# Layer norm, multi-head attention and a gated output projection

A Trainium2 kernel in raw Bass, and a series of changes to it. Each change is traced through the code, then its result is given.

The kernel runs in three phases whose SBUF stacks `pa`, `pc` and `pd` are opened one after the other on the same bytes, so buffers of different phases overlie each other. Phase A goes through eight chunks of 512 rows: DVE normalises, PE transposes and multiplies with weights split into high and low parts, ACT and DVE empty PSUM, and SP stores queries, keys, values, running sums and gates to DRAM. Attention goes through eight quads of four heads in 40 steps each, with the parity `qn % 2` choosing among the `Qs`, `Ks` and `Vs` buffers. The low halves of quad 0's queries and keys are loaded in chunk 2 and others of its loads are issued inside the last chunk of phase A, and the first loads of the output phase inside the last quad. Semaphores order the engines and their DMAs, and those in `credited` start from `START` = 8.

## The inputs

The reference program's inputs, by name, type and shape:

~~~text
L0_attn_x: float32 [2, 2048, 512]
L0_attn_Wq: float32 [512, 512]
L0_attn_Wk: float32 [512, 512]
L0_attn_Wv: float32 [512, 512]
L0_attn_Wo: float32 [512, 512]
L0_ffn_weight: float32 [512, 512]
L0_ffn_bias: float32 [512]
L0_ffn_ln_gamma: float32 [512]
L0_ffn_ln_beta: float32 [512]
~~~

## The kernel

This version passes the check below. Parts that the changes do not touch are left out, as marked.

~~~python
from contextlib import ExitStack
import concourse.bass as bass
from concourse import mybir
F32 = mybir.dt.float32
F32R = mybir.dt.float32r
BF16 = mybir.dt.bfloat16
F16 = mybir.dt.float16
ACT = mybir.ActivationFunctionType
ALU = mybir.AluOpType
AX = mybir.AxisListType
P = 128
B, T, D, H = 2, 2048, 512, 16
DH = D // H
KT = D // P
HQ = P // DH
NQ = H // HQ
NQUAD = B * NQ
CW = 512
NCH = T // CW
CT = CW // P
NT = T // P
SCALE = float(T) ** -0.5
EPS = 1e-5
BIG = 1e30
STACK = 3 * DH
MROW = STACK
NSTEP = sum(CT * c + CT for c in range(NCH))
STEPS = [(c, j) for c in range(NCH) for j in range(CT * c + CT)]
NPAIR = HQ // 2
START = 8
GROUPS = STEPS[::2]
NG = len(GROUPS)
FIRST = [GROUPS.index((c, 0)) for c in range(NCH)]
HALF = NT // 2
RING = 4
NBS = 3
NDIAG = NCH * CT
MXC = CT + 2
def max_banks():
    banks = []
    for h in range(HQ):
        for i in range(NT):
            for f in range((i + 1) // CT):
                banks.append(([(h, i, f * CW, CW)], slice(h, h + 1), slice(i * MXC + f, i * MXC + f + 1)))
    for i in range(NT):
        w = (i + 1) % CT * P
        if w:
            slot = i * MXC + (i + 1) // CT
            heads = max(1, CW // w)
            for h in range(0, HQ, heads):
                banks.append(([(h + x, i, (i + 1) // CT * CW, w) for x in range(heads)], slice(h, h + heads), slice(slot, slot + 1)))
    return banks
def diagonal(seg):
    h, tile, k0, w = seg
    return k0 + w == (tile + 1) * P
def quarter_of(bank):
    return bank[0][0][1] // CT
MAXB = sorted(max_banks(), key=quarter_of)
NMB = len(MAXB)
ENDS = [sum(quarter_of(bank) <= q for bank in MAXB) for q in range(NCH)]
NLOW = ENDS[1]
def width(s):
    c, j = STEPS[s]
    return CW - max(0, j - CT * c) * P
def on_diagonal(s):
    c, j = STEPS[s]
    return j >= CT * c
def diagonals_before(s):
    return sum(on_diagonal(i) for i in range(s))
def summed(gr, last):
    c, j = GROUPS[gr]
    return not (last and c > 0 and j >= CT * c)
def summed_before(gr, last):
    return sum(summed(g, last) for g in range(gr))
OWN_STEPS = 19
FIRST_STEPS = 8
TURN_LAG = 4
def step_time(s):
    return width(s) + P
OWN = NMB * sum(step_time(s) for s in range(OWN_STEPS)) // sum(step_time(s) for s in range(NSTEP))
UPFRONT = NMB - OWN
def max_order(banks):
    order, due = [], []
    for q, k in banks:
        order.append(("bank", q, k))
        if k + 1 in ENDS:
            due.append((len(order) + TURN_LAG, q, ENDS.index(k + 1)))
        if due and len(order) >= due[0][0]:
            order.append(("turn", *due.pop(0)[1:]))
    return order + [("turn", *d[1:]) for d in due]
def max_entries():
    early = max_order([(0, k) for k in range(NLOW)])
    pieces = [(0, 0, FIRST_STEPS, [(0, k) for k in range(NLOW, ENDS[2])]), (0, FIRST_STEPS, OWN_STEPS, [(0, k) for k in range(ENDS[2], NMB)])]
    for qn in range(NQUAD):
        if qn:
            pieces.append((qn, 0, OWN_STEPS, [(qn, k) for k in range(UPFRONT, NMB)]))
        pieces.append((qn, OWN_STEPS, NSTEP, [(qn + 1, k) for k in range(UPFRONT) if qn + 1 < NQUAD]))
    order = max_order([bank for piece in pieces for bank in piece[3]])
    shares, start = {}, 0
# ... lines 100 to 107 left out
            to = start + (upto - start) * past // whole
            shares[qn, s, h] = range(len(early) + k, len(early) + to)
            k = to
        start = upto
    return early + order, len(early), shares
ENTRIES, NEARLY, SHARES = max_entries()
def max_bank(n):
    return 1 + n % 2 if n < NEARLY else n % NBS
def used_before(n):
    held = [m for m in range(max(0, n - 2 * NBS), n) if max_bank(m) == max_bank(n)]
    return held[-1] if held else None
def banks_upto(n):
    return sum(e[0] == "bank" for e in ENTRIES[:n + 1])
def turns_upto(n):
    return sum(e[0] == "turn" for e in ENTRIES[:n + 1])
def max_share(qn, s, h):
    return SHARES.get((qn, s, h), [])
EARLY_CHUNKS = range(NCH - 1, 2 * NCH)
EARLY_SLOTS = 2 * CT
EARLY_SHARE = -(-NEARLY // len(EARLY_CHUNKS))
def early_share(n, slot):
    if n not in EARLY_CHUNKS or slot < 0:
        return []
    at = EARLY_CHUNKS.index(n) * EARLY_SHARE
    marks = [at + EARLY_SHARE * x // EARLY_SLOTS for x in (slot, slot + 1)]
    return range(min(marks[0], NEARLY), min(marks[1], NEARLY))
def early_slot(product, m):
    return {"queries": m - 2, "gate": 2 + m, "keys": 6 + m if m < 2 else -1}[product]
def build(nc, x, Wq, Wk, Wv, Wo, Wf, bias, gamma, beta, out):
    top = ExitStack()
    with top:
        def sem(name):
            return top.enter_context(nc.semaphore(name))
        def sbuf(stack, name, shape, dt):
            return stack.enter_context(nc.sbuf_tensor(name, shape, dt))
        def psum(stack, name, shape):
            return stack.enter_context(nc.psum_tensor(name, shape, F32))
        q_hi = nc.dram_tensor("q_hi", [B * D, T], F32).ap()
        q_lo = nc.dram_tensor("q_lo", [B * D, T], F32).ap()
        k_hi = nc.dram_tensor("k_hi", [B * D, T], F32).ap()
        k_lo = nc.dram_tensor("k_lo", [B * D, T], F32).ap()
        v_quad = nc.dram_tensor("v_quad", [NQUAD * P, NT * P], F32).ap()
        v_cum = nc.dram_tensor("v_cum", [B * D, T], F32).ap()
        m_rows = nc.dram_tensor("m_rows", [NQUAD * NCH * HQ, CW], F32).ap()
        gate = nc.dram_tensor("gate", [B * T, D], F32).ap()
        num_t = nc.dram_tensor("num_t", [B * D, T], F32).ap()
        l_rows = nc.dram_tensor("l_rows", [B * H, T], F32).ap()
        r_rows = nc.dram_tensor("r_rows", [B * H, T], F32).ap()
        ident = sbuf(top, "ident", [P, P], F32)
        ones = sbuf(top, "ones", [P, P], F32)
        pa = ExitStack()
        w_hi = [sbuf(pa, f"w_hi{i}", [P, KT, D], F32R) for i in range(3)]
        w_lo = [sbuf(pa, f"w_lo{i}", [P, KT, D], F32R) for i in range(3)]
        wf_t = sbuf(pa, "wf_t", [P, KT, D], F32R)
        ahead = sbuf(pa, "ahead", [P, 2 * P + 1], F32)
        xt = sbuf(pa, "xt", [P, CT, D], F32)
        xn = sbuf(pa, "xn", [P, CT, D], F32)
        xh = [sbuf(pa, "xh0", [P, KT, CW], F32R)]
        xl = [sbuf(pa, "xl0", [P, KT, CW], F32R)]
        yh = sbuf(pa, "yh", [P, KT, CW], F32R)
        yl = sbuf(pa, "yl", [P, KT, CW], F32R)
        xh.append(sbuf(pa, "xh1", [P, KT, CW], F32R))
        xl.append(sbuf(pa, "xl1", [P, KT, CW], F32R))
        st_hi = [sbuf(pa, f"st_hi{i}", [P, CW], F32R) for i in range(4)]
        st_lo = [sbuf(pa, f"st_lo{i}", [P, CW], F32R) for i in range(4)]
        vs = sbuf(pa, "vs", [P, CT, D], F32)
        cs = [sbuf(pa, f"cs{i}", [P, CW], F32) for i in range(NQ)]
        carry = sbuf(pa, "carry", [P, NQ], F32)
        zb = [sbuf(pa, f"zb{i}", [P, D], F32) for i in range(2)]
        gs = [sbuf(pa, f"gs{i}", [P, D], F32) for i in range(2)]
        bias_b = sbuf(pa, "bias_b", [P, D], F32)
        zeros = sbuf(pa, "zeros", [P, CW], F32)
        gam = sbuf(pa, "gam", [P, KT], F32)
        bet = sbuf(pa, "bet", [P, KT], F32)
        stats = sbuf(pa, "stats", [P, CT, 6], F32)
        mv = sbuf(pa, "mv", [P, CT, 2], F32)
        ve = [sbuf(pa, f"ve{i}", [P, CT], F32) for i in range(2)]
        rstd = sbuf(pa, "rstd", [P, CT], F32)
        vr = sbuf(pa, "vr", [P, CT], F32)
        r2 = [sbuf(pa, f"r2{i}", [P, CT], F32) for i in range(2)]
        mhalf = sbuf(pa, "mhalf", [P, CT], F32)
        wabs = sbuf(pa, "wabs", [P, 1], F32)
        wsc = sbuf(pa, "wsc", [P, 4], F32)
        w_stage = [sbuf(pa, f"w_stage{i}", [P, KT, D], F32) for i in range(4)]
        psT = [psum(pa, f"psT{i}", [P, CW]) for i in range(4)]
        psP = [psum(pa, f"psP{i}", [P, CW]) for i in range(4)]
        psW = psP[3]
        pa.close()
        pc = ExitStack()
        Pb = [sbuf(pc, f"Pb{i}", [P, HQ, CW], F32) for i in range(RING)]
        acc = [[sbuf(pc, f"acc{i}_{p}", [P, 2, CW], F32) for p in range(NPAIR)] for i in range(2)]
        cum = [sbuf(pc, f"cum{i}", [P, CW], F32) for i in range(2)]
        E = [sbuf(pc, f"E{i}", [P, CW], F32) for i in range(2)]
        later = sbuf(pc, "later", [P, CW], F16)
        tot = sbuf(pc, "tot", [P, 1], F32)
        halves = [sbuf(pc, f"half{i}", [P, HQ, T // 2], F32R) for i in range(2)]
        Vs = [sbuf(pc, f"Vs{i}", [P, NT, P], F32) for i in range(2)]
        halves += [sbuf(pc, f"half{i}", [P, HQ, T // 2], F32R) for i in range(2, 8)]
        Qs = [[halves[6], halves[0]], [halves[2], halves[4]]]
        Ks = [[halves[7], halves[1]], [halves[3], halves[5]]]
        negm = sbuf(pc, "negm", [P, CW], BF16)
        mx = sbuf(pc, "mx", [P, HQ * NT, MXC], F32)
        mtop = sbuf(pc, "mtop", [P, NCH, 2 * HQ * CT], F32)
        mrow = [sbuf(pc, f"mrow{c}", [2 * HQ * CT, P], F32R) for c in range(NCH)]
        psL = psum(pc, "psL", [P, CW])
        psM = [psum(pc, f"psM{i}", [P, CW]) for i in range(NBS)]
        psS = [psum(pc, f"psS{i}", [P, CW]) for i in range(NBS)]
        psO = psum(pc, "psO", [P, CW])
        pc.close()
        pd = ExitStack()
        xr = [sbuf(pd, f"xr{i}", [P, CT, D], F32) for i in range(2)]
        gr = [sbuf(pd, f"gr{i}", [P, CT, D], F32) for i in range(2)]
        oo = [sbuf(pd, f"oo{i}", [P, CT, D], F32) for i in range(2)]
        sg = [sbuf(pd, f"sg{i}", [P, D], F32) for i in range(2)]
        at_half = [sbuf(pd, "at_half", [P, 10 * P + 8], F32)]
        lr = sbuf(pd, "lr", [P, H * T // P], F32)
        wo_h = sbuf(pd, "wo_h", [P, KT, D], F32R)
        wo_l = sbuf(pd, "wo_l", [P, KT, D], F32R)
        ac = [sbuf(pd, "ac0", [P, KT, CW], F32)]
        rb = [sbuf(pd, "rb0", [P, KT, CW], F32)]
        at_half.append(sbuf(pd, "at_values", [P, 15 * 2 * P], F32))
        ac += [sbuf(pd, f"ac{i}", [P, KT, CW], F32) for i in range(2, NCH)]
        rb += [sbuf(pd, f"rb{i}", [P, KT, CW], F32) for i in range(2, NCH)]
        ah = [sbuf(pd, "ah1", [P, KT, CW], F32R)]
        al = [sbuf(pd, f"al{i}", [P, KT, CW], F32R) for i in range(2)]
        at_half.append(sbuf(pd, "at_other", [P, 9 * 2 * P], F32))
        ah.insert(0, sbuf(pd, "ah0", [P, KT, CW], F32R))
        ac.insert(1, sbuf(pd, "ac1", [P, KT, CW], F32))
        rb.insert(1, sbuf(pd, "rb1", [P, KT, CW], F32))
        wo_s = rb[1]
        psD = [psum(pd, f"psD{i}", [P, D]) for i in range(8)]
        pd.close()
        const_a = sem("const_a")
        bias_in = sem("bias_in")
        xt_in = sem("xt_in")
        xt_used = sem("xt_used")
        w_in = [sem(f"w_in{i}") for i in range(4)]
        whi_done = sem("whi_done")
        wlo_done = sem("wlo_done")
        wabs_done = sem("wabs_done")
        wtot_done = sem("wtot_done")
        wprep = sem("wprep")
        tern_done = sem("tern_done")
        wf_done = sem("wf_done")
        T_full = sem("T_full")
        V_full = sem("V_full")
        P_full = sem("P_full")
        ln_own = sem("ln_own")
        dve_waited = sem("dve_waited")
        ve_done = sem("ve_done")
        rstd_done = sem("rstd_done")
        vr_done = sem("vr_done")
        xh_done = sem("xh_done")
        xl_done = sem("xl_done")
        bet_done = sem("bet_done")
        betl_done = sem("betl_done")
        B_full = sem("B_full")
        bias_done = sem("bias_done")
        yh_done = sem("yh_done")
        yl_done = sem("yl_done")
        hi_done = sem("hi_done")
        lo_done = sem("lo_done")
        st_out = [sem(f"st_out{i}") for i in range(4)]
        vs_done = sem("vs_done")
        vs_out = sem("vs_out")
        cs_done = sem("cs_done")
        carry_done = sem("carry_done")
        cs_out = [sem(f"cs_out{i}") for i in range(NQ)]
        zb_done = sem("zb_done")
        gs_done = sem("gs_done")
        gs_out = [sem(f"gs_out{i}") for i in range(2)]
        const_c = sem("const_c")
        FOR_MAXIMA = 4
        ones_in = [[sem(f"ones_in{i}{half}") for half in range(2)] for i in range(2)]
        kq_low = [sem(f"kq_low{i}") for i in range(2)]
# ... lines 283 to 331 left out
        AT_GATE, AT_KEYS, AT_VALUES, NPU = NQ, NQ + CT, 2 * NQ + CT, 2 * NQ + 2 * CT
        NCHUNK = B * NCH
        last_step = [STEPS.index((c, CT * c + CT - 1)) for c in range(NCH)]
        credited = [mrow_done, P_full, yl_done, V_full, vs_out, gs_done, cs_done, zb_done, carry_done, ost_done, lst_done, L_full, pv_done, sum_done, sel_done, later_done, SE_done, NE_done, exp_done, mx_done, sub_done, oo_done, sg_done, E_done,
                    *st_out, *gs_out, *cs_out, *ost_out, *lst_out, *oo_out, mul_done, al_done, D_full]
        block = top.enter_context(nc.Block())
        def phase_a_over(eng):
            for s in range(4):
                eng.wait_ge(st_out[s], START + NCHUNK * 2 * 32)
            eng.wait_ge(vs_out, START + NCHUNK * NQ * 16)
            for m in range(NQ):
                eng.wait_ge(cs_out[m], START + NCHUNK * 16)
            for s in range(2):
                eng.wait_ge(gs_out[s], START + NCHUNK * (CT // 2) * 16)
            eng.wait_ge(carry_done, START + NCHUNK * NQ)
            eng.wait_ge(T_full, KT + NCHUNK * KT)
            eng.wait_ge(V_full, START + NCHUNK * NQ)
            eng.wait_ge(P_full, START + NCHUNK * NPU)
        def attention_over(eng):
            for s in range(2):
                eng.wait_ge(ost_out[s], START + NQUAD * NCH // 2 * 16)
                eng.wait_ge(lst_out[s], START + NQUAD * NCH // 2 * 16)
            eng.wait_ge(L_full, START + NQUAD * NCH)
            eng.wait_ge(NE_done, START + NQUAD * NCH)
            eng.wait_ge(ost_done, START + NQUAD * NCH)
        def quads(body):
            for qn in range(NQUAD):
                body(qn, qn % 2, qn < NQUAD - 1, qn > 0)
        def numerators(b, c):
            return num_t[bass.ds(b * D, D), c * CW:(c + 1) * CW].rearrange("(k p) w -> p k w", p=P)
        all_banks = [bank[:] for bank in psM] + [bank[:] for bank in psS]
        WIDE = STEPS.index((3, 0)) * HQ
        def score_bank(n, last):
            return all_banks[(n - WIDE) % len(all_banks)] if last and n >= WIDE else psS[n % NBS][:]
        def weights(s, h):
            c, j = STEPS[s]
            return Pb[s % RING][:, h, :] if j else acc[c % 2][h // 2][:, h % 2, :]
        def batches(eng, body):
            with eng.Fori(0, B - 1) as b:
                body(b, True)
            body(B - 1, False)
        def turned(m, k):
            return (KT if m else 0) + m * KT + k + 1
        def turn_bank(m, k):
            return psT[k % 2 if m else k]
        def chunks(body):
            for n in range(NCHUNK):
                body(n, n % NCH, n + 1 < NCHUNK)
        @block.sync
        def _(sp):
# ... lines 382 to 392 left out
            def load_x(n):
                sp.wait_ge(xt_used, n)
                sp.dma_start(xt[:], x_v[n]).then_inc(xt_in, 16)
            load_x(1)
            def load_half(qn, par, half):
                cols = slice(half * T // 2, (half + 1) * T // 2)
                def heads(a):
                    return a[bass.ds(qn * P, P), cols].rearrange("(h d) t -> d h t", d=DH)
                into = (kq_low, kq_high)[half][par]
                for g, (qa, ka) in enumerate(((q_hi, k_hi), (q_lo, k_hi), (q_hi, k_lo))):
                    rows = slice(g * DH, (g + 1) * DH)
                    sp.dma_start(Qs[par][half][rows].bitcast(F32), heads(qa)).then_inc(into, 16)
                    sp.dma_start(Ks[par][half][rows].bitcast(F32), heads(ka)).then_inc(into, 16)
            def load_ones(par, half):
                sp.dma_start(Ks[par][half][MROW:MROW + 1].bitcast(F32).rearrange("o h t -> o (h t)"),
                             ones[0:HQ * T // 2 // P, :]).then_inc(ones_in[par][half], 16)
            def load_values(qn, par):
                sp.dma_start(Vs[par][:], v_quad[bass.ds(qn * P, P), :].rearrange("p (j n) -> p j n", n=P)).then_inc(v_in[par], 16)
            def store_maxima(m, c):
                sp.wait_ge(mrow_done, START + NCH * m + c + 1)
                for h in range(HQ):
                    sp.dma_start(Qs[m % 2][c // 2][MROW:MROW + 1, h, c % 2 * CW:(c % 2 + 1) * CW].bitcast(F32),
                                 mrow[c][h * CT:(h + 1) * CT, :].bitcast(F32)).then_inc(mrow_in[c], 16)
                sp.dma_start(m_rows[bass.ds((NCH * m + c) * HQ, HQ), :].rearrange("h (i p) -> (h i) p", p=P),
                             mrow[c][HQ * CT:2 * HQ * CT, :].bitcast(F32)).then_inc(m0_out[c], 16)
            def load_chunk(m, c):
                i, cols = c % 2, slice(c * CW, (c + 1) * CW)
                sp.wait_ge(ost_out[i], START + (m * (NCH // 2) + c // 2) * 16)
                sp.dma_start(cum[i][:], v_cum[bass.ds(m * P, P), cols]).then_inc(cum_in[i], 16)
                if c == 0:
                    sp.wait_ge(sub_done, START + m * NCH)
                    sp.dma_start(tot[:], v_cum[bass.ds(m * P, P), T - 1:T],
                                 allow_slow_non_contiguous=True).then_inc(tot_in, 16)
                sp.wait_ge(lst_out[i], START + (m * (NCH // 2) + c // 2) * 16)
                sp.wait_ge(m0_out[c], (m + 1) * 16)
                for h in range(HQ):
                    sp.dma_start(E[i][h * DH:(h + 1) * DH, :],
                                 m_rows[bass.ds((NCH * m + c) * HQ + h, 1), :].broadcast_to([DH, CW])).then_inc(e_in[i], 16)
            def chunk(n, c, ahead):
                b, cols = n // NCH, slice(c * CW, (c + 1) * CW)
                def store_parts(k):
                    hi, lo = (q_hi, q_lo) if k < NQ else (k_hi, k_lo)
                    rows = bass.ds(b * D + (k % NQ) * P, P)
                    sp.wait_ge(hi_done, n * 2 * NQ + k + 1)
                    sp.dma_start(hi[rows, cols], st_hi[k % 4][:].bitcast(F32)).then_inc(st_out[k % 4], 16)
                    sp.wait_ge(lo_done, n * 2 * NQ + k + 1)
                    sp.dma_start(lo[rows, cols], st_lo[k % 4][:].bitcast(F32)).then_inc(st_out[k % 4], 16)
                for k in range(NQ):
                    store_parts(k)
                if n + 2 < NCHUNK:
                    load_x(n + 2)
                for j in range(CT):
                    sp.wait_ge(gs_done, START + n * CT + j + 1)
                    sp.dma_start(gate_t[n * CT + j], gs[j % 2][:]).then_inc(gs_out[j % 2], 16)
                for k in range(NQ, 2 * NQ):
                    store_parts(k)
                if n == EARLY_CHUNKS[0] - 1:
                    for k in range(4):
                        sp.wait_ge(st_out[k], START + 2 * 2 * 32)
                    sp.wait_ge(whi_done, 3)
                    sp.wait_ge(wlo_done, 3)
                    load_half(0, 0, 0)
                    load_ones(0, 0)
                if n == NCHUNK - 3:
                    store_maxima(0, 0)
                if n == NCHUNK - 1:
                    store_maxima(0, 1)
                    sp.wait_ge(P_full, START + n * NPU + AT_GATE + CT)
                    load_chunk(0, 0)
                    load_values(0, 0)
                    load_half(0, 0, 1)
                    load_ones(0, 1)
                    load_chunk(0, 1)
                sp.wait_ge(vs_done, (n + 1) * CT)
                for m in range(NQ):
                    sp.dma_start(v_quad[bass.ds(b * D + m * P, P), cols].rearrange("p (j n) -> p j n", n=P),
                                 vs[:, :, m * P:(m + 1) * P]).then_inc(vs_out, 16)
                for m in range(NQ):
                    sp.wait_ge(cs_done, START + n * NQ + m + 1)
                    sp.dma_start(v_cum[bass.ds(b * D + m * P, P), cols], cs[m][:]).then_inc(cs_out[m], 16)
            chunks(chunk)
            phase_a_over(sp)
            def store_chunk(qn, c):
                i, cols = c % 2, slice(c * CW, (c + 1) * CW)
                sp.wait_ge(ost_done, START + qn * NCH + c + 1).then_inc(sp_waited, 1)
                sp.dma_start(num_t[bass.ds(qn * P, P), cols], cum[i][:]).then_inc(ost_out[i], 16)
                sp.wait_ge(lst_done, START + qn * NCH + c + 1).then_inc(sp_waited, 1)
                sp.dma_start(l_rows[bass.ds(qn * HQ, HQ), cols], E[i][::DH, :]).then_inc(lst_out[i], 16)
            for half in range(2):
                load_half(1, 1, half)
                load_ones(1, half)
            load_values(1, 1)
            def denominators(b):
                sp.dma_start(lr[:], l_rows[bass.ds(b * H, H), :].rearrange("r (a w) -> (r a) w", w=H * T // P)).then_inc(lr_in, 16)
            def reciprocals(b):
                sp.wait_ge(lrec_done, b + 1)
                sp.dma_start(r_rows[bass.ds(b * H, H), :].rearrange("r (a w) -> (r a) w", w=H * T // P), lr[:]).then_inc(r_out, 16)
                sp.wait_ge(r_out, (b + 1) * 16)
            def spread(b, c):
                for k in range(KT):
                    for h in range(HQ):
                        sp.dma_start(rb[c][h * DH:(h + 1) * DH, k, :],
                                     r_rows[bass.ds(b * H + k * HQ + h, 1), c * CW:(c + 1) * CW].broadcast_to([DH, CW])).then_inc(r_in[c], 16)
            def quad(qn, par, more, follows):
                if not more:
                    sp.wait_ge(pv_done, START + (NQUAD - 1) * NSTEP)
                    for i in range(2):
                        sp.wait_ge(lst_out[i], START + NQ * NCH // 2 * 16)
                    denominators(0)
                    sp.dma_start(wo_s[:], w_o).then_inc(wo_in, 16)
                if follows:
                    store_chunk(qn - 1, NCH - 1)
                    load_chunk(qn, 1)
                    if more:
                        sp.wait_ge(pv_done, START + qn * NSTEP)
                        load_half(qn + 1, 1 - par, 1)
                        load_values(qn + 1, 1 - par)
                store_chunk(qn, 0)
                store_maxima(qn, 2)
                load_chunk(qn, 2)
                if not more:
                    reciprocals(0)
                    for i in range(2):
                        sp.wait_ge(ost_out[i], START + NQ * NCH // 2 * 16)
                        sp.dma_start(ac[i][:], numerators(0, i)).then_inc(ac_in[i], 16)
                store_chunk(qn, 1)
                store_maxima(qn, 3)
                load_chunk(qn, 3)
                if more:
                    store_maxima(qn + 1, 0)
                else:
                    spread(0, 0)
                store_chunk(qn, 2)
                if more:
                    load_chunk(qn + 1, 0)
                    store_maxima(qn + 1, 1)
                else:
                    sp.wait_ge(wo_done, 2)
                    spread(0, 1)
                if qn + 2 < NQUAD:
                    sp.wait_ge(pv_done, START + qn * NSTEP + STEPS.index((NCH - 1, NT // 2)))
                    load_half(qn + 2, par, 0)
            quads(quad)
            store_chunk(NQUAD - 1, NCH - 1)
# ... lines 537 to 555 left out
            for s in range(2):
                sp.wait_ge(oo_out[s], START + NCHUNK // 2 * 16)
        @block.gpsimd
        def _(pool):
# ... lines 560 to 567 left out
            def powers(n):
                for i, to in enumerate((rstd, r2[n % 2])):
                    pool.wait_ge(ve_done, 2 * n + i + 1)
                    g.tensor_tensor(to[:], ve[i][:], mhalf[:], ALU.pow).then_inc(rstd_done, 1)
            def weight_low(i):
                pool.wait_ge(whi_done, i + 1)
                g.tensor_tensor(w_lo[i][:], w_stage[i + 1][:], w_hi[i][:].bitcast(F32), ALU.subtract).then_inc(wlo_done, 1)
# ... lines 575 to 589 left out
            g.affine_select(out=masks_none, in_=masks_none, compare_op=ALU.is_gt, fill=-BIG, base=P - 1,
                            pattern=[[0, HQ]], channel_multiplier=-1).then_inc(const_c, 1)
            for n in range(2, NCHUNK):
                powers(n)
            def quad(qn, par, more, follows):
                exps = qn * NSTEP * HQ
                def select(s):
                    c, j = STEPS[s]
                    o = (j - CT * c) * P
                    for p in range(NPAIR):
                        pool.wait_ge(exp_done, START + exps + s * HQ + 2 * p + 2).then_inc(pool_waited, 1)
                        tile = (Pb[s % RING][:, 2 * p:2 * p + 2] if j else acc[c % 2][p])[:, :, o:o + P]
                        g.affine_select(out=tile, in_=tile, compare_op=ALU.is_ge, fill=0.0, base=0,
                                        pattern=[[0, 2], [1, P]], channel_multiplier=-1).then_inc(sel_done, 1)
# ... lines 604 to 647 left out
        def _(act):
            a = nc.scalar
            def weight_high(i):
                act.wait_ge(w_in[i + 1], 16)
                a.copy(w_hi[i][:], w_stage[i + 1][:]).then_inc(whi_done, 1)
            def x_high(m, k):
                act.wait_ge(T_full, turned(m, k))
                a.copy(xh[m % 2][:, k, :], turn_bank(m, k)[:]).then_inc(xh_done, 1)
            def y_high(m, k):
                a.activation(yh[:, k, :], turn_bank(m, k)[:], ACT.Identity, bias=zeros[:, 0:1], scale=gam[:, k:k + 1]).then_inc(yh_done, 1)
# ... lines 658 to 667 left out
            for k in range(KT):
                a.activation(xh[1][:, k, 0:P], zeros[:, 0:P], ACT.Identity, bias=bet[:, k:k + 1], scale=1.0).then_inc(bet_done, 1)
            for k in range(KT):
                act.wait_ge(T_full, KT + k + 1)
                a.copy(wf_t[:, k, :], psT[2 + k % 2][:]).then_inc(wf_done, 1)
            def max_rows(entries):
                for n in entries:
                    kind, m, c = ENTRIES[n]
                    if kind == "turn":
                        act.wait_ge(M_full, n + 1)
                        if m > 0:
                            act.wait_ge(mrow_in[c], m * HQ * 16)
                            act.wait_ge(m0_out[c], m * 16)
                        a.mul(mrow[c][:], all_banks[max_bank(n)][0:2 * HQ * CT, 0:P], -1.0).then_inc(mrow_done, 1)
            def chunk(n, c, ahead):
                def high(k):
                    act.wait_ge(P_full, START + n * NPU + (k if k < NQ else AT_KEYS + k - NQ) + 1)
                    act.wait_ge(st_out[k % 4], START + (n * 2 + k // 4) * 32)
                    a.copy(st_hi[k % 4][:], psP[k % 4][:]).then_inc(hi_done, 1)
# ... lines 687 to 694 left out
                for k in range(KT):
                    high(NQ + k)
                    max_rows(early_share(n, early_slot("keys", k)))
                    if ahead:
                        x_high(n + 1, k)
                        y_high(n + 1, k)
                act.wait_ge(vs_out, START + n * NQ * 16)
                act.wait_ge(V_full, START + n * NQ)
                for j in range(CT):
                    act.wait_ge(P_full, START + n * NPU + AT_VALUES + j + 1)
                    a.copy(vs[:, j, :], psP[j % 4][:]).then_inc(vs_done, 1)
            chunks(chunk)
# ... lines 707 to 737 left out
            def high(n, c):
                act.wait_ge(D_full, START + (n - 1) * CT)
                for k in range(KT):
                    act.wait_ge(mul_done, START + n * KT + k + 1)
                    a.copy(ah[c % 2][:, k, :], ac[c][:, k, :]).then_inc(ah_done, 1)
            def load_xg(n, c):
                act.dma_start(xr[c % 2][:], x_v[n]).then_inc(xg_in[c % 2], 16)
                act.dma_start(gr[c % 2][:], gate_v[n]).then_inc(xg_in[c % 2], 16)
# ... lines 746 to 765 left out
        def _(dve):
            v = nc.vector
            def moments(n):
                own = n * 2 * CT
                dve.wait_ge(xt_in, (n + 1) * 16)
                for j in range(CT):
                    v.bn_stats(stats[:, j, :], xt[:, j, :]).then_inc(ln_own, 1)
                dve.wait_ge(ln_own, own + CT).then_inc(dve_waited, 1)
                for j in range(CT):
                    v.bn_aggr(mv[:, j, :], stats[:, j, :]).then_inc(ln_own, 1)
                dve.wait_ge(ln_own, own + 2 * CT)
                v.tensor_scalar(ve[0][:], mv[:, :, 1], EPS, None, ALU.add).then_inc(ve_done, 1)
            def normal(n):
                dve.wait_ge(rstd_done, 2 * n + 1)
                if n:
                    dve.wait_ge(T_full, turned(n - 1, KT - 1))
                for j in range(CT):
                    ins = v.tensor_scalar(xn[:, j, :], xt[:, j, :], mv[:, j, 0:1], rstd[:, j:j + 1], ALU.subtract, ALU.mult)
                ins.then_inc(xt_used, 1)
                v.tensor_tensor(vr[:], mv[:, :, 1], rstd[:], ALU.mult).then_inc(vr_done, 1)
                dve.wait_ge(vr_done, 2 * n + 1)
                v.tensor_tensor(vr[:], vr[:], rstd[:], ALU.mult).then_inc(vr_done, 1)
                dve.wait_ge(vr_done, 2 * n + 2)
                v.tensor_scalar(ve[1][:], vr[:], EPS, None, ALU.add).then_inc(ve_done, 1)
            def x_low(m, k):
                dve.wait_ge(yh_done if m else xh_done, m * KT + k + 1)
                v.tensor_tensor(xl[m % 2][:, k, :], turn_bank(m, k)[:], xh[m % 2][:, k, :].bitcast(F32), ALU.subtract).then_inc(xl_done, 1)
            def y_low(m, k):
                dve.wait_ge(yh_done, m * KT + k + 1)
                v.scalar_tensor_tensor(out=yl[:, k, :], in0=turn_bank(m, k)[:], scalar=gam[:, k:k + 1], in1=yh[:, k, :].bitcast(F32),
                                       op0=ALU.mult, op1=ALU.subtract).then_inc(yl_done, 1)
# ... lines 797 to 816 left out
            for k in range(KT):
                dve.wait_ge(bet_done, k + 1)
                v.scalar_tensor_tensor(out=xl[1][:, k, 0:P], in0=ones[:], scalar=bet[:, k:k + 1], in1=xh[1][:, k, 0:P].bitcast(F32),
                                       op0=ALU.mult, op1=ALU.subtract).then_inc(betl_done, 1)
            def maxima(entries):
# ... lines 822 to 841 left out
            def row_maxima(m, c):
                dve.wait_ge(mx_done, START + m * NMB + ENDS[c])
                slots = mx[:].rearrange("p (h t) c -> p h t c", h=HQ)[:, :, c * CT:(c + 1) * CT, :]
                for i in range(2):
                    top = mtop[:, c, i * HQ * CT:(i + 1) * HQ * CT].rearrange("p (h t) -> p h t", h=HQ)
                    v.tensor_reduce(top, slots[:, :, :, 0:CT + 1 + i], AX.X, ALU.max).then_inc(mtop_done, 1)
            def chunk(n, c, ahead):
                def low(k):
                    dve.wait_ge(hi_done, n * 2 * NQ + k + 1)
                    v.tensor_tensor(st_lo[k % 4][:], psP[k % 4][:], st_hi[k % 4][:].bitcast(F32), ALU.subtract).then_inc(lo_done, 1)
                if n == EARLY_CHUNKS[0]:
                    dve.wait_ge(const_c, FOR_MAXIMA)
                if ahead:
                    moments(n + 1)
                low(0)
                low(1)
                if ahead:
                    normal(n + 1)
                low(2)
# ... lines 861 to 868 left out
                for j in range(CT):
                    dve.wait_ge(P_full, START + n * NPU + AT_GATE + j + 1)
                    dve.wait_ge(gs_done, START + n * CT + max(0, j - 1))
                    v.scalar_tensor_tensor(out=zb[j % 2][:], in0=psP[j % 4][:], scalar=r2[n % 2][:, j:j + 1], in1=bias_b[:],
                                           op0=ALU.mult, op1=ALU.add).then_inc(zb_done, 1)
                    maxima(early_share(n, early_slot("gate", j)))
                for k in range(KT):
                    low(NQ + k)
                    maxima(early_share(n, early_slot("keys", k)))
                    if ahead:
                        x_low(n + 1, k)
                        y_low(n + 1, k)
# ... lines 881 to 890 left out
            def reciprocals(b):
                dve.wait_ge(lr_in, (b + 1) * 16)
                v.reciprocal(lr[:], lr[:]).then_inc(lrec_done, 1)
            def numerators(qn, c):
                i, k = c % 2, qn * NCH + c
                dve.wait_ge(pv_done, START + qn * NSTEP + last_step[c] + 1)
                dve.wait_ge(SE_done, START + k + 1)
                v.tensor_tensor(cum[i][:], psO[:], cum[i][:], ALU.add).then_inc(ost_done, 1)
            def denominators(qn, c):
                i, k = c % 2, qn * NCH + c
                dve.wait_ge(L_full, START + k + 1)
                dve.wait_ge(NE_done, START + k + 1)
                v.tensor_tensor(E[i][:], psL[:], E[i][:], ALU.add).then_inc(lst_done, 1)
# ... lines 904 to 922 left out
            def low(n, c):
                for k in range(KT):
                    dve.wait_ge(ah_done, n * KT + k + 1)
                    v.tensor_tensor(al[c % 2][:, k, :], ac[c][:, k, :], ah[c % 2][:, k, :].bitcast(F32), ALU.subtract).then_inc(al_done, 1)
# ... lines 927 to 943 left out
        def _(pe):
            t = nc.tensor
            pe.wait_ge(const_a, 4)
            def transposes(bank, src, at, full):
                for j in range(CT):
                    ins = t.transpose(bank[:, j * P:(j + 1) * P], src[:, j, at * P:(at + 1) * P], ident[:])
                ins.then_inc(full, 1)
            def turn_x(m, k):
                pe.wait_ge(xt_used, m + 1)
                if m:
                    pe.wait_ge(cs_done, START + (m - 1) * NQ + min(k - 1, 0))
                    pe.wait_ge(yl_done, START + m * KT + k - 1)
                transposes(turn_bank(m, k), xn, k, T_full)
            def gate_weights():
# ... lines 958 to 965 left out
                pe.wait_ge(betl_done, KT)
                for i, part in enumerate((xh[1], xl[1])):
                    for k in range(KT):
                        ins = t.matmul(psT[2][:], part[:, k, 0:P], wf_t[:, k, :], start=(i + k == 0), stop=(i == 1 and k == KT - 1))
# ... lines 970 to 998 left out
            def early(n, slot):
                entries = early_share(n, slot)
                if entries:
                    pe.wait_ge(const_c, FOR_MAXIMA)
                    pe.wait_ge(cs_done, START + n * NQ)
                max_scores(entries)
            def chunk(n, c, ahead):
                X, XL = xh[n % 2], xl[n % 2]
                def product(bank, parts, weights=None):
                    for a, (left, right) in enumerate(parts):
                        if n == 0 and weights is not None and a != 1:
                            pe.wait_ge((whi_done, None, wlo_done)[a], weights + 1)
                        for k in range(KT):
                            ins = t.matmul(psP[bank][:], left(k), right(k), start=(a + k == 0),
                                           stop=(a == len(parts) - 1 and k == KT - 1))
                    ins.then_inc(P_full, 1)
                def part(src, cols=slice(None)):
                    return lambda k: src[:, k, cols]
# ... lines 1017 to 1031 left out
                for m in range(NQ):
# ... lines 1033 to 1035 left out
                    early(n, early_slot("keys", m))
                    if ahead:
                        turn_x(n + 1, m)
                for j in range(CT):
# ... lines 1040 to 1043 left out
                for m in range(NQ):
                    if m < 2:
                        pe.wait_ge(yl_done, START + min(n + 2, NCHUNK) * KT - 1 + m)
                    elif n:
                        pe.wait_ge(cs_done, START + (n - 1) * NQ + m + 1)
# ... lines 1049 to 1055 left out
            chunks(chunk)
            pe.wait_ge(vs_done, NCHUNK * CT)
            def scores(qn, par, s, h, last=False):
                c, j = STEPS[s]
# ... lines 1060 to 1078 left out
            def quad(qn, par, more, follows):
                V = Vs[par]
# ... lines 1081 to 1103 left out
                def row_sums(qn, c, final):
                    last = FIRST[c + 1] if c + 1 < NCH else NG
                    pe.wait_ge(sum_done, START + (qn * NG + summed_before(last, final)) * NPAIR)
                    for h in range(HQ):
                        ins = t.matmul(psL[h * DH:(h + 1) * DH, :], ones[:, 0:DH], acc[c % 2][h // 2][:, h % 2, :],
                                       start=False, stop=True, skip_group_check=True)
                    ins.then_inc(L_full, 1)
                def run(s, ahead, slots):
                    for h in range(HQ):
                        if ahead:
                            scores(*ahead, s, h, not more)
                        if slots is not None:
                            max_scores(max_share(qn, slots, h))
                run(1, (qn, par), None)
                if qn == 0:
                    pe.wait_ge(cs_done, START + NCHUNK * NQ)
                def ahead(s):
                    if s + 2 < NSTEP:
                        run(s + 2, (qn, par), s)
                    elif s + 2 > NSTEP and more:
                        run(0, (qn + 1, 1 - par), s)
                    else:
                        run(None, None, s)
                for gr, (c, j) in enumerate(GROUPS):
                    s = 2 * gr
                    ahead(s)
                    if on_diagonal(s):
                        ahead(s + 1)
                    values(s)
                    if j == 0 and (c > 0 or follows):
                        row_sums(*((qn, c - 1, not more) if c else (qn - 1, NCH - 1, False)))
                    if not on_diagonal(s):
                        ahead(s + 1)
                    values(s + 1)
                if not more:
# ... lines 1139 to 1161 left out
_INS = ["L0_attn_x", "L0_attn_Wq", "L0_attn_Wk", "L0_attn_Wv", "L0_attn_Wo", "L0_ffn_weight", "L0_ffn_bias",
        "L0_ffn_ln_gamma", "L0_ffn_ln_beta"]
def kernel(**inputs):
# ... lines 1165 to 1169 left out
    for name in _INS:
        a = np.ascontiguousarray(inputs[name])
        arrays[f"in_{name}"] = a
        args.append(nc.dram_tensor(f"in_{name}", a.shape, mybir.dt.from_np(a.dtype), kind="ExternalInput").ap())
    out = nc.dram_tensor("out_0", (B, T, D), F32, kind="ExternalOutput").ap()
# ... lines 1175 to 1178 left out
~~~

## The check

Each version is built for the chip and then run in the instruction-level simulator with its race detector on. The run must end, and the outputs must be finite and agree with the reference within bounds. A version can fail by a data race (a PSUM bank conflict among them), a semaphore race, a deadlock, NaN or inf, wrong values, a read of memory that it has not written, or a refusal by the build. The simulator fills memory that was never written with NaN and refuses most reads of bytes that still belong to an earlier tile.

## Change 1, to the kernel above

This one passes the check and is taken as given; some later changes start from it.

~~~diff
--- before.py
+++ after.py
@@ -159,15 +159,12 @@
         w_hi = [sbuf(pa, f"w_hi{i}", [P, KT, D], F32R) for i in range(3)]
         w_lo = [sbuf(pa, f"w_lo{i}", [P, KT, D], F32R) for i in range(3)]
         wf_t = sbuf(pa, "wf_t", [P, KT, D], F32R)
-        ahead = sbuf(pa, "ahead", [P, 2 * P + 1], F32)
         xt = sbuf(pa, "xt", [P, CT, D], F32)
         xn = sbuf(pa, "xn", [P, CT, D], F32)
-        xh = [sbuf(pa, "xh0", [P, KT, CW], F32R)]
-        xl = [sbuf(pa, "xl0", [P, KT, CW], F32R)]
+        xh = [sbuf(pa, f"xh{i}", [P, KT, CW], F32R) for i in range(2)]
+        xl = [sbuf(pa, f"xl{i}", [P, KT, CW], F32R) for i in range(2)]
         yh = sbuf(pa, "yh", [P, KT, CW], F32R)
         yl = sbuf(pa, "yl", [P, KT, CW], F32R)
-        xh.append(sbuf(pa, "xh1", [P, KT, CW], F32R))
-        xl.append(sbuf(pa, "xl1", [P, KT, CW], F32R))
         st_hi = [sbuf(pa, f"st_hi{i}", [P, CW], F32R) for i in range(4)]
         st_lo = [sbuf(pa, f"st_lo{i}", [P, CW], F32R) for i in range(4)]
         vs = sbuf(pa, "vs", [P, CT, D], F32)
@@ -225,7 +222,7 @@
         wo_l = sbuf(pd, "wo_l", [P, KT, D], F32R)
         ac = [sbuf(pd, "ac0", [P, KT, CW], F32)]
         rb = [sbuf(pd, "rb0", [P, KT, CW], F32)]
-        at_half.append(sbuf(pd, "at_values", [P, 15 * 2 * P], F32))
+        at_half.append(sbuf(pd, "at_values", [P, 7 * CW - 2 * P], F32))
         ac += [sbuf(pd, f"ac{i}", [P, KT, CW], F32) for i in range(2, NCH)]
         rb += [sbuf(pd, f"rb{i}", [P, KT, CW], F32) for i in range(2, NCH)]
         ah = [sbuf(pd, "ah1", [P, KT, CW], F32R)]
@@ -457,16 +454,17 @@
                     store_maxima(0, 0)
                 if n == NCHUNK - 1:
                     store_maxima(0, 1)
-                    sp.wait_ge(P_full, START + n * NPU + AT_GATE + CT)
-                    load_chunk(0, 0)
-                    load_values(0, 0)
-                    load_half(0, 0, 1)
-                    load_ones(0, 1)
-                    load_chunk(0, 1)
                 sp.wait_ge(vs_done, (n + 1) * CT)
                 for m in range(NQ):
                     sp.dma_start(v_quad[bass.ds(b * D + m * P, P), cols].rearrange("p (j n) -> p j n", n=P),
                                  vs[:, :, m * P:(m + 1) * P]).then_inc(vs_out, 16)
+                if n == NCHUNK - 1:
+                    sp.wait_ge(P_full, START + NCHUNK * NPU)
+                    load_values(0, 0)
+                    load_ones(0, 1)
+                    for c in range(2):
+                        load_chunk(0, c)
+                    load_half(0, 0, 1)
                 for m in range(NQ):
                     sp.wait_ge(cs_done, START + n * NQ + m + 1)
                     sp.dma_start(v_cum[bass.ds(b * D + m * P, P), cols], cs[m][:]).then_inc(cs_out[m], 16)
~~~

## Change 2, to the kernel above

~~~diff
--- before.py
+++ after.py
@@ -457,16 +457,17 @@
                     store_maxima(0, 0)
                 if n == NCHUNK - 1:
                     store_maxima(0, 1)
-                    sp.wait_ge(P_full, START + n * NPU + AT_GATE + CT)
-                    load_chunk(0, 0)
-                    load_values(0, 0)
-                    load_half(0, 0, 1)
-                    load_ones(0, 1)
-                    load_chunk(0, 1)
                 sp.wait_ge(vs_done, (n + 1) * CT)
                 for m in range(NQ):
                     sp.dma_start(v_quad[bass.ds(b * D + m * P, P), cols].rearrange("p (j n) -> p j n", n=P),
                                  vs[:, :, m * P:(m + 1) * P]).then_inc(vs_out, 16)
+                if n == NCHUNK - 1:
+                    sp.wait_ge(P_full, START + NCHUNK * NPU)
+                    load_values(0, 0)
+                    load_ones(0, 1)
+                    for c in range(2):
+                        load_chunk(0, c)
+                    load_half(0, 0, 1)
                 for m in range(NQ):
                     sp.wait_ge(cs_done, START + n * NQ + m + 1)
                     sp.dma_start(v_cum[bass.ds(b * D + m * P, P), cols], cs[m][:]).then_inc(cs_out[m], 16)
~~~

The change moves the last chunk's loads behind its `v_quad` stores, reorders them, and makes them wait for the final `P_full` count instead of the gate count. Two things are to be checked: whether `P_full` reaches `START + NCHUNK * NPU` without any store that SP issues after the wait, and whether the phase-A buffers under `cum`, `E`, `Vs[0]` and the loaded halves have no reader left then.

`vs_done` is raised by ACT's copies into `vs`, and each copy first waits `P_full, START + n * NPU + AT_VALUES + j + 1`. For n = 7 and j = 3 that is START + 112 + 12 + 4 = START + 128, the value of the new wait. SP has already waited for `vs_done` 32, so the new wait is met on arrival. `load_chunk(0, c)` asks `ost_out`, `lst_out` and `sub_done` only for their credit, and `m0_out[c]` for 16, which the two earlier `store_maxima` calls send. No later store is needed.

`cum` and `E` overlie `wf_t`, `halves[0]` overlies `xt` and `xn`, `halves[1]` overlies `xh[0]` and `xl[0]`, and `Vs[0]` overlies `yh`. `product` raises `P_full` on its last matmul, and the Trainium skill (TensorE: Matmul & The Clock Gate) says that matmuls complete in program order. So 128 counts close every product and the transposes of `xn` before them. `turn_x` waited `xt_used` 8, which ends DVE's reads of `xt`. In chunk 6 PE waited `yl_done` START + 32, which ends `x_low` and `y_low`. No reader is left.

Verdict: it passes the check.

Result: the version passed the check.

## Change 3, on top of change 1

~~~diff
--- before.py
+++ after.py
@@ -222,7 +222,7 @@
         wo_l = sbuf(pd, "wo_l", [P, KT, D], F32R)
         ac = [sbuf(pd, "ac0", [P, KT, CW], F32)]
         rb = [sbuf(pd, "rb0", [P, KT, CW], F32)]
-        at_half.append(sbuf(pd, "at_values", [P, 7 * CW - 2 * P], F32))
+        at_half.append(sbuf(pd, "at_values", [P, 15 * 2 * P], F32))
         ac += [sbuf(pd, f"ac{i}", [P, KT, CW], F32) for i in range(2, NCH)]
         rb += [sbuf(pd, f"rb{i}", [P, KT, CW], F32) for i in range(2, NCH)]
         ah = [sbuf(pd, "ah1", [P, KT, CW], F32R)]
~~~

The change lengthens `at_values` from `7 * CW - 2 * P` to `15 * 2 * P` floats, which moves every later output-phase buffer up by 2 KiB per partition. Two things are to be checked: whether `ac[1]` and `rb[1]`, filled during the last quad, cover only halves that quad does not read, and whether `ac[2]` and `ah[0]` are written only when the attention buffers beneath them are finished with.

The last quad is qn = 7 with par = 1, so its scores read `Qs[1]` and `Ks[1]`. With 3840 floats in `at_values`, `ac[1]` spans bytes 182304 to 190496 and `rb[1]` 190496 to 198688. `halves[6]` and `halves[7]`, which are `Qs[0][0]` and `Ks[0][0]`, span 173088 to 205856 and hold both. SP fills them behind `pv_done` START + 280, the end of quad 6, and PE finishes matmuls in order. `load_half(qn + 2, par, 0)` needs qn + 2 < 8, so quad 6 reloads neither. Both buffers cover only idle halves.

`ah[0]` spans 174112 to 182304. `Ks[1][1]` ends at 173088, so `ah[0]` lies inside `Qs[0][0]`, and it copies `ac[0]`, which SP loads behind the same `pv_done` wait. `ac[2]` starts at 107552, right at the end of `Vs[1]`, over `Qs[1][0]`. SP's quad loads `ac[i]` for `i in range(2)`, and after its quads comes `store_chunk(NQUAD - 1, NCH - 1)`. That waits `ost_done` START + 32, which DVE raises after `pv_done` START + 320. What SP sends to `ac[2]` behind it meets no reader of attention. The other moved buffers, `al` and `ah[1]` among them, get the addresses that they have in the kernel above, whose attention stack is the same and which passes.

Verdict: it passes the check.

Result: the version passed the check.

## Change 4, to the kernel above

~~~diff
--- before.py
+++ after.py
@@ -444,6 +444,12 @@
                 for j in range(CT):
                     sp.wait_ge(gs_done, START + n * CT + j + 1)
                     sp.dma_start(gate_t[n * CT + j], gs[j % 2][:]).then_inc(gs_out[j % 2], 16)
+                if n == NCHUNK - 1:
+                    sp.wait_ge(P_full, START + n * NPU + AT_GATE + CT)
+                    load_half(0, 0, 1)
+                    load_ones(0, 1)
+                    load_chunk(0, 0)
+                    load_values(0, 0)
                 for k in range(NQ, 2 * NQ):
                     store_parts(k)
                 if n == EARLY_CHUNKS[0] - 1:
@@ -457,11 +463,6 @@
                     store_maxima(0, 0)
                 if n == NCHUNK - 1:
                     store_maxima(0, 1)
-                    sp.wait_ge(P_full, START + n * NPU + AT_GATE + CT)
-                    load_chunk(0, 0)
-                    load_values(0, 0)
-                    load_half(0, 0, 1)
-                    load_ones(0, 1)
                     load_chunk(0, 1)
                 sp.wait_ge(vs_done, (n + 1) * CT)
                 for m in range(NQ):
~~~

The change issues most of the last chunk's loads before its key stores, with `load_half` and `load_ones` first, and leaves `load_chunk(0, 1)` after `store_maxima(0, 1)`. Two things are to be checked: whether `xh[0]`, `xl[0]`, `yh` and `wf_t` have no reader left once the gate count of `P_full` is reached, and whether the waits inside `load_chunk(0, 0)` can be met before the key stores are issued.

The wait is for START + 112 + 4 + 4 = START + 120, which covers queries 0 to 3 and gate products 4 to 7 of chunk 7. Keys and values, 8 to 15, remain, and `X, XL = xh[n % 2], xl[n % 2]` makes them read `xh[1]` and `xl[1]`. Those lie under `halves[2]`, which is not loaded here. `halves[1]` covers `xh[0]` and `xl[0]`, used by the products of chunk 6. `Vs[0]` covers `yh`, and `cum[0]` and `E[0]` cover `wf_t`, the operands of the gate. `halves[0]` covers `xt` and `xn`, last read for the transposes of chunk 6, which waited `xt_used` 8. Matmuls complete in program order, so these reads are over. DVE's `x_low` and `y_low` ended before `yl_done` START + 32, which PE waited for in chunk 6.

`load_chunk(0, 0)` waits `ost_out[0]`, `sub_done` and `lst_out[0]` at START, their credit. Its last wait is `m0_out[0]` at 16, raised by `store_maxima(0, 0)`, which SP issued at n = 5. None of these depends on a key store of chunk 7. `load_chunk(0, 1)` needs `m0_out[1]` and still stands behind `store_maxima(0, 1)`. Each load is issued once, so the counts stay whole.

Verdict: it passes the check.

Result: the version passed the check.

## Change 5, on top of change 1

~~~diff
--- before.py
+++ after.py
@@ -216,7 +216,7 @@
         gr = [sbuf(pd, f"gr{i}", [P, CT, D], F32) for i in range(2)]
         oo = [sbuf(pd, f"oo{i}", [P, CT, D], F32) for i in range(2)]
         sg = [sbuf(pd, f"sg{i}", [P, D], F32) for i in range(2)]
-        at_half = [sbuf(pd, "at_half", [P, 10 * P + 8], F32)]
+        at_half = [sbuf(pd, "at_half", [P, CW + CW // 2 + 1], F32)]
         lr = sbuf(pd, "lr", [P, H * T // P], F32)
         wo_h = sbuf(pd, "wo_h", [P, KT, D], F32R)
         wo_l = sbuf(pd, "wo_l", [P, KT, D], F32R)
~~~

The change shortens `at_half` to `CW + CW // 2 + 1` floats, which moves `lr`, `wo_h` and every output-phase buffer after them down by 2048 bytes per partition. Two things are to be checked: whether `lr` and `wo_h` are written only when the last quad needs no bytes of `E[1]`, `later` and `tot` beneath them, and whether `ah[0]` is written only after the last read of `Ks[1][1]`.

`sg` ends at byte 53248 of the output stack, where `E[0]` begins in the attention stack. `at_half` now has 769 floats, 3076 bytes, and `lr` takes 56352 to 57376. `E[1]` spans 55296 to 57344 and `later` starts at 57344, so `lr` covers the last 992 bytes of `E[1]` and the first 32 of `later`. SP issues `denominators(0)` at the top of quad 7, behind `pv_done` START + 280 and `lst_out` START + 128, which both count earlier quads. `later` has 512 columns for 2048 positions, so it is refilled per chunk, in quad 7 too. The load reports on `lr_in`, for which DVE's `reciprocals` waits, while `later_done` counts something else. The write of `later` is unordered with the load of `lr`: a data race.

`E[1]` is a second fault, since it still holds chunk 3 of quad 6. DVE's `denominators(6, 3)` is held until `L_full` START + 28, raised in quad 7's first group, so a refill of `later` can come before it. `wo_h` comes from `wo_s`, whose load is issued after that of `lr`, and `ah[0]` copies `ac[0]`, loaded behind `reciprocals(0)`, so both come later than the load of `lr`.

Verdict: it fails with a data race.

Result: the version failed with a data race.

~~~text
RaceCondition: Single-core race (core 0)
WRITE(later) without proper synchronization with prior op WRITE(lr) that updates lr_in to 16, but this WRITE only waited on lr_in >= 0. The prior op is SDMA packets on HWDGE queue of SP (qSPDynamicHW) engines 0,1,2,3,4,5,6,7,8,9,10,11,12,13,14,15 (#710 on engine 0).
Prior Instruction I-1228 :  SP DMACopy wait:S[lst_out1]>=136 out=[dt.float32@lr_set:[[256, 128], [1, 256]]] in=[dt.float32@l_rows_set:[[256, 128], [1, 256]]] queue=qSPDynamicHW mode=Copy oob_is_err=True cce_op=AluOpType.bypass single_packet=False ant_dge_precooked=True  update:S[lr_in]+=16
Current Instruction I-3016 :  PL Iota out=[dt.float16@later_set:[[512, 128], [1, 512]]] pattern=[[-1, 512]] base=2047 channel_multiplier=0  update:S[later_done]++1
~~~

## Change 6, on top of change 4

~~~diff
--- before.py
+++ after.py
@@ -444,12 +444,6 @@
                 for j in range(CT):
                     sp.wait_ge(gs_done, START + n * CT + j + 1)
                     sp.dma_start(gate_t[n * CT + j], gs[j % 2][:]).then_inc(gs_out[j % 2], 16)
-                if n == NCHUNK - 1:
-                    sp.wait_ge(P_full, START + n * NPU + AT_GATE + CT)
-                    load_half(0, 0, 1)
-                    load_ones(0, 1)
-                    load_chunk(0, 0)
-                    load_values(0, 0)
                 for k in range(NQ, 2 * NQ):
                     store_parts(k)
                 if n == EARLY_CHUNKS[0] - 1:
@@ -463,11 +457,23 @@
                     store_maxima(0, 0)
                 if n == NCHUNK - 1:
                     store_maxima(0, 1)
+                    sp.wait_ge(P_full, START + n * NPU + AT_GATE + CT)
+                    load_chunk(0, 0)
+                    load_values(0, 0)
+                    load_half(0, 0, 1)
+                    load_ones(0, 1)
                     load_chunk(0, 1)
                 sp.wait_ge(vs_done, (n + 1) * CT)
                 for m in range(NQ):
                     sp.dma_start(v_quad[bass.ds(b * D + m * P, P), cols].rearrange("p (j n) -> p j n", n=P),
                                  vs[:, :, m * P:(m + 1) * P]).then_inc(vs_out, 16)
+                if n == NCHUNK - 1:
+                    sp.wait_ge(P_full, START + NCHUNK * NPU)
+                    load_values(0, 0)
+                    load_ones(0, 1)
+                    for c in range(2):
+                        load_chunk(0, c)
+                    load_half(0, 0, 1)
                 for m in range(NQ):
                     sp.wait_ge(cs_done, START + n * NQ + m + 1)
                     sp.dma_start(v_cum[bass.ds(b * D + m * P, P), cols], cs[m][:]).then_inc(cs_out[m], 16)
~~~

The change moves the last chunk's early loads back behind `store_maxima(0, 1)` and adds a second issue of the same loads after the `v_quad` stores. Two things are to be checked: whether the counts of `cum_in`, `e_in`, `tot_in`, `v_in`, `ones_in` and `kq_high` still match what their waiters expect, and whether no consumer touches `cum`, `E`, `Vs[0]` or the halves before the second loads land.

`load_values(0, 0)` adds 16 to `v_in[0]` and now runs twice, so quad 0's total is 32. In the same way `kq_high[0]` goes from 96 to 192, `ones_in[0][1]` and `tot_in` from 16 to 32, and each `e_in` from 64 to 128. A waiter counting one load is satisfied by the first. PE enters attention after `pe.wait_ge(vs_done, NCHUNK * CT)`, the count 32 that SP also passes just before the second loads, so consumers are not held back until those land. Both checks fail.

The fault met first comes before any consumer. SP's first instruction after the new `P_full` wait is the second `load_values(0, 0)`, which rewrites all of `Vs[0]`. Between the two loads SP waits for `vs_done`, `P_full` and the semaphores of `load_chunk(0, 1)`, and none of these counts the first load of `Vs[0]`. The Trainium skill (DMA: Bandwidth & Descriptors) says that two DMAs on one queue are not ordered and that only the completion semaphore orders them. Two writes of `Vs[0]` can be in flight together: a data race. Both bring the same rows of `v_quad`, so this overlap alone would not harm a chip, but the doubled counts could.

Verdict: it fails with a data race.

Result: the version failed with a data race.

~~~text
RaceCondition: Single-core race (core 0)
WRITE(Vs0) without proper synchronization with prior op WRITE(Vs0) that updates v_in0 to 16, but this WRITE only waited on v_in0 >= 0. Both are SDMA packets (numbered per (queue, engine) ring, over the whole run, in the order their producers registered them): prior is packets on HWDGE queue of SP (qSPDynamicHW) engines 0,1,2,3,4,5,6,7,8,9,10,11,12,13,14,15 (#260 on engine 0); current is packets on HWDGE queue of SP (qSPDynamicHW) engines 0,1,2,3,4,5,6,7,8,9,10,11,12,13,14,15 (#277 on engine 0): same ring (engine 0), but no packet from #260 up to (not including) #277 carries DMB or WB, and a bi [cut]
[cut]
~~~

## Change 7, on top of change 3

~~~diff
--- before.py
+++ after.py
@@ -454,6 +454,12 @@
                     store_maxima(0, 0)
                 if n == NCHUNK - 1:
                     store_maxima(0, 1)
+                    sp.wait_ge(P_full, START + n * NPU + AT_GATE + CT)
+                    load_chunk(0, 0)
+                    load_values(0, 0)
+                    load_half(0, 0, 1)
+                    load_ones(0, 1)
+                    load_chunk(0, 1)
                 sp.wait_ge(vs_done, (n + 1) * CT)
                 for m in range(NQ):
                     sp.dma_start(v_quad[bass.ds(b * D + m * P, P), cols].rearrange("p (j n) -> p j n", n=P),
~~~

The change adds an issue of the last chunk's loads before the `vs_done` wait, gated on the gate count of `P_full`, and keeps the existing loads after the `v_quad` stores. Two things are to be checked: whether `xh[1]` and `xl[1]`, now under `Ks[0][1]` and `Vs[0]`, have no reader left at that gate count, and whether the load semaphores' totals match what their waiters expect.

In the version it starts from, `xh[1]` spans bytes 81920 to 90112 and `xl[1]` 98304 to 106496. `Ks[0][1]`, which is `halves[1]`, spans 74784 to 91168 and covers all of `xh[1]`. `Vs[0]` spans 91168 to 99360 and covers the first 1056 bytes of `xl[1]`, columns 0 to 263 of k = 0. The added wait is for START + 120, and SP's key stores before it reach START + 124 through `hi_done` 64. The four value products of chunk 7 are counts 125 to 128, and for n = 7 they read `X` = `xh[1]` and `XL` = `xl[1]`.

`load_chunk(0, 0)` goes to `cum[0]`, `E[0]` and `tot`, over `wf_t` and `xt`. Next, `load_values(0, 0)` writes `Vs[0]` while the first value product may still read `xl[1]`: a data race, and on a chip it could corrupt the values. `load_half(0, 0, 1)` repeats it on `xh[1]`, one call later.

With the second place each load runs twice, so `v_in[0]` reaches 32 in place of 16, and the second `load_values` rewrites `Vs[0]` with no wait on the first. That fault stands behind `vs_done` 32 and is met afterwards.

Verdict: it fails with a data race.

Result: the version failed with a data race.

~~~text
RaceCondition: Single-core race (core 0)
WRITE(Vs0) without proper synchronization with prior op READ(xl1) which is PE instruction #1680, but this WRITE is only synchronized with PE instructions through #1675. The current op is SDMA packets on HWDGE queue of SP (qSPDynamicHW) engines 0,1,2,3,4,5,6,7,8,9,10,11,12,13,14,15 (#260 on engine 0).
Prior Instruction I-12940 :  PE Matmult out=[dt.float32@psP0_set:[[512, 128], [1, 512]]] in=[dt.float32r@w_hi2_set:[[2048, 128], [1, 512]], dt.float32r@xl1_set:[[2048, 128], [1, 128]]] start_tensor_calc=False stop_tensor_calc=False tile_size=(128, 128) tile_position=(0, 0) 
[cut]
~~~
